# A change to a kernel

A Trainium2 kernel in Tile for eight cores. Each change is traced through the code before it is run; then its result is given, and at the end why.

## The inputs

From the reference program:

~~~python
kernel_name = 'mk_prb_d1_jaxref_r8_327a07'
_drawn_inputs = setup_float32
def setup_float32(seed: int=0):
    np.random.seed(seed)
    _w = jnp.asarray
    def _L0_attn_setup():
        import jax, jax.numpy as jnp
        import numpy as np
        D = 128
        K_LOW1 = D // 4
        K_LOW2 = D // 4
        def mix_precision_matmul(x, w):
            d = x.shape[-1]
            w1 = w[:K_LOW1]
            wh = w[K_LOW1:d - K_LOW2]
            w2 = w[d - K_LOW2:]
            y1 = jnp.matmul(x[..., :K_LOW1].astype(jnp.float16), w1.astype(jnp.float16)).astype(jnp.float32)
            yh = jnp.matmul(x[..., K_LOW1:d - K_LOW2], wh)
            y2 = jnp.matmul(x[..., d - K_LOW2:].astype(jnp.float16), w2.astype(jnp.float16)).astype(jnp.float32)
            return y1 + yh + y2
        key = jax.random.key(0)
        k1, k2, k3, k4 = jax.random.split(key, 4)
        B, N, d = (8, 256, D)
        x = jax.random.normal(k1, (B, N, d), dtype=jnp.float32)
        weight_qkv = jax.random.normal(k2, (d, 3 * d), dtype=jnp.float32) * d ** (-0.5)
        out_w = jax.random.normal(k3, (d, d), dtype=jnp.float32) * d ** (-0.5)
        out_b = jax.random.normal(k4, (d,), dtype=jnp.float32) * 0.01
        return {'x': x, 'weight_qkv': weight_qkv, 'out_w': out_w, 'out_b': out_b}
    _L0_attn_in = _L0_attn_setup()
    def _L0_ffn_setup():
        import jax, jax.numpy as jnp
        import numpy as np
        B, T = (2, 256)
        D_MODEL, D_HIDDEN = (128, 256)
        N_EXPERTS, TOP_K = (8, 2)
        N_TOKENS = B * T
        CAPACITY = 2 * N_TOKENS * TOP_K // N_EXPERTS
        key = jax.random.key(0)
        k_x, k_rw, k_w, k_v, k_o = jax.random.split(key, 5)
        x = jax.random.normal(k_x, (B, T, D_MODEL), jnp.float32)
        router_w = jax.random.normal(k_rw, (N_EXPERTS, D_MODEL), jnp.float32) * D_MODEL ** (-0.5)
        router_b = jnp.zeros((N_EXPERTS,), jnp.float32)
        W = jax.random.normal(k_w, (N_EXPERTS, D_MODEL, D_HIDDEN), jnp.float32) * D_MODEL ** (-0.5)
        V = jax.random.normal(k_v, (N_EXPERTS, D_MODEL, D_HIDDEN), jnp.float32) * D_MODEL ** (-0.5)
        W_out = jax.random.normal(k_o, (N_EXPERTS, D_HIDDEN, D_MODEL), jnp.float32) * D_HIDDEN ** (-0.5)
        return {'x': x, 'router_w': router_w, 'router_b': router_b, 'W': W, 'V': V, 'W_out': W_out}
    _L0_ffn_in = _L0_ffn_setup()
    _d = {'L0_attn_x': _L0_attn_in['x'], 'L0_attn_weight_qkv': _L0_attn_in['weight_qkv'], 'L0_attn_out_w': _L0_attn_in['out_w'], 'L0_attn_out_b': _L0_attn_in['out_b'], 'L0_ffn_router_w': _L0_ffn_in['router_w'], 'L0_ffn_router_b': _L0_ffn_in['router_b'], 'L0_ffn_W': _L0_ffn_in['W'], 'L0_ffn_V': _L0_ffn_in['V'], 'L0_ffn_W_out': _L0_ffn_in['W_out']}
    _x0 = _d['L0_attn_x']
    _d['L0_attn_x'] = jax.random.normal(jax.random.fold_in(jax.random.key(0), 1), (4, 1024, 128), dtype=_x0.dtype)
    del _x0
    return _d
def setup_float32(seed=0):
    import zlib
    import numpy as np
    out = dict(_drawn_inputs(seed))
    spreads = {'L0_ffn_router_b': (0.0, 0.1)}
    factors = {'L0_attn_out_b': 5.679}
    for name, (base, spread) in spreads.items():
        noise = np.random.default_rng([zlib.crc32(name.encode()), seed]).standard_normal(out[name].shape)
        drawn = base * np.exp(spread * noise) if base else spread * noise
        out[name] = jnp.asarray(drawn.astype(out[name].dtype))
    for name, factor in factors.items():
        out[name] = (out[name] * factor).astype(out[name].dtype)
    return out
def setup_inputs():
    return {k: jnp.asarray(v).astype(jnp.bfloat16) for k, v in setup_float32(0).items()}
~~~

## The kernel

This version passes the check below.

~~~python
from contextlib import ExitStack
from concourse import mybir
import concourse.bass as bass
A = mybir.AluOpType
AF = mybir.ActivationFunctionType
X = mybir.AxisListType.X
ET = mybir.EngineType
BF = mybir.dt.bfloat16
F32 = mybir.dt.float32
I32 = mybir.dt.int32
I16 = mybir.dt.int16
U16 = mybir.dt.uint16
ALL = [list(range(8))]
def input_shard_spec():
    e = ("core_a", "core_b", "hbm")
    return {
        "L0_attn_x": (("core_a", "core_b"), None, None),
        "L0_ffn_W": (e, None, None),
        "L0_ffn_V": (e, None, None),
        "L0_ffn_W_out": (e, None, None),
    }
def kernel(tc, ins, outs):
    nc = tc.nc
    xf = ins["L0_attn_x"].rearrange("b t d -> (b t) d")
    out = outs[0].rearrange("b t d -> (b t) d")
    xd = nc.dram_tensor("xn_rows", [4096, 144], I16)
    nc.scalar.preload_act_table_set("natural_log_exp_and_others")
    with tc.manual_schedule(engines={ET.PE, ET.Activation, ET.DVE, ET.Pool}), tc.sbuf_pool(name="sb", bufs=1) as sb, tc.psum_pool(name="ps", bufs=1) as ps, ExitStack() as stack:
        def S(shape, dtype=BF, name=None, **k):
            return sb.tile(shape, dtype, name=name, **k)
        def P(shape, dtype, name, tag, bufs):
            return ps.tile(shape, dtype, name=name, tag=tag, bufs=bufs)
        MTp = S([128, 192], name="MTp")
        MT = MTp[:, 32:64]
        MR = S([128, 8, 16], F32, name="MR")
        TL = S([128, 8, 2], F32, name="TL")
        YAs = [S([128, 8, 128], name=f"YA{h}") for h in range(2)]
        every = S([128, 8, 4, 128], name="every")
        nc.vector.memset(MTp[:], 0.0)
        cc = stack.enter_context(
            tc.collective(
                replica_groups=ALL,
                shared_outs=[MT, MR[:], TL[:], YAs[0][:], YAs[1][:], every[:], xd[:, :]],
                sems=13,
            )
        )
        sems = iter(list(cc.sems))
        def send(dst, src, acquire, **kw):
            recv = next(sems)
            inc = cc.remote_dma_broadcast_einops(dst, src, remote_sem=recv, **kw)
            cc.wait_inc(recv, inc, acquire=[acquire])
        x_sb = S([128, 8, 128], name="x_sb")
        xv = xf[:, :].rearrange("(j p) d -> p j d", p=128)
        nc.sync.dma_start(out=x_sb[:], in_=xv)
        rw_sb = S([128, 128], name="rw_sb")
        rb_bc = S([128, 8], name="rb_bc")
        wqkv = S([128, 384], name="wqkv")
        ow = S([128, 128], name="ow")
        w_e = S([128, 2, 256], name="w_e")
        wo_e = S([128, 2, 128], name="wo_e")
        nc.vector.memset(rw_sb[:], 0.0)
        nc.scalar.dma_start(out=rw_sb[0:8, :], in_=ins["L0_ffn_router_w"][:, :])
        nc.scalar.dma_start(out=rb_bc[:], in_=ins["L0_ffn_router_b"][:].partition_broadcast(128))
        nc.scalar.dma_start(out=wqkv[:], in_=ins["L0_attn_weight_qkv"][:, :])
        nc.scalar.dma_start(out=ow[:], in_=ins["L0_attn_out_w"][:, :])
        pid = nc.sync.partition_id()
        x_q = S([128, 4, 128], name="x_q")
        nc.sync.dma_start(out=w_e[:, 0, :], in_=ins["L0_ffn_W"][0, :, :])
        nc.sync.dma_start(out=w_e[:, 1, :], in_=ins["L0_ffn_V"][0, :, :])
        nc.sync.dma_start(out=wo_e[:], in_=ins["L0_ffn_W_out"][0, :, :].rearrange("(h p) d -> p h d", p=128))
        nc.sync.dma_start(out=x_q[:], in_=xf[bass.ds((pid % 2) * 512, 512), :].rearrange("(p i) d -> p i d", i=4))
        Wvo = S([128, 128], name="Wvo")
        nc.sync.dma_start(out=Wvo[127:128, :], in_=ins["L0_attn_out_b"][:].unsqueeze(0))
        def xo(off, j):
            return x_sb[:, bass.ds(off + j, 1), :].rearrange("p a d -> p (a d)")
        def xs(off, j):
            return x_sb[:, bass.ds(4 - off + j, 1), :].rearrange("p a d -> p (a d)")
        ident = S([128, 128], name="ident")
        U = S([128, 128], name="U")
        SL = S([128, 128], name="SL")
        ones = S([128, 128], name="ones")
        nc.vector.memset(ones[:], 1.0)
        eps = S([128, 1], F32, name="eps")
        nc.vector.memset(eps[:], 1e-5)
        xnT = S([128, 8, 128], name="xnT")
        nc.vector.memset(xnT[:].bitcast(I32), 0x3F803F80)
        NM = S([128, 4, 128], name="NM")
        nc.vector.memset(NM[:], 0.0)
        p_t = nc.tensor.partition_id()
        o_t = nc.tensor.snap((p_t % 2) * 4)
        p_v = nc.vector.partition_id()
        o_v = nc.vector.snap((p_v % 2) * 4)
        p_a = nc.scalar.partition_id()
        o_a = nc.scalar.snap((p_a % 2) * 4)
        nc.gpsimd.affine_select(
            out=ident[:], in_=ones[:], compare_op=A.is_equal, fill=0.0, base=0, pattern=[[-1, 128]], channel_multiplier=1
        )
        last = S([128, 128], name="last")
        nc.gpsimd.affine_select(
            out=last[:], in_=ones[:], compare_op=A.is_equal, fill=0.0, base=-127, pattern=[[0, 128]], channel_multiplier=1
        )
        Rm = S([128, 128], name="Rm")
        nc.vector.tensor_tensor(Rm[:], ident[:], last[:], A.subtract)
        it32 = S([128, 2, 2], I32, name="it32")
        itf = S([128, 1], F32, name="itf")
        nc.gpsimd.iota(it32[:, 0, :], pattern=[[0, 2]], base=0, channel_multiplier=1)
        p_g = nc.gpsimd.partition_id()
        o_g = nc.gpsimd.snap((p_g % 2) * 4)
        io8 = S([128, 2, 8, 4], U16, name="io8")
        nc.gpsimd.iota(io8[:], pattern=[[0, 2], [1, 8], [0, 4]], base=0, channel_multiplier=0)
        CS = S([128, 128], name="CS")
        nc.gpsimd.memset(CS[:, 0:1], 0.0)
        nc.gpsimd.memset(CS[:, 32:128], 4.0)
        nc.gpsimd.affine_select(
            out=U[:], in_=ones[:], compare_op=A.is_ge, fill=0.0, base=0, pattern=[[1, 128]], channel_multiplier=-1
        )
        nc.gpsimd.affine_select(
            out=SL[:], in_=ones[:], compare_op=A.is_gt, fill=0.0, base=0, pattern=[[-1, 128]], channel_multiplier=1
        )
        io256 = S([128, 256], BF, name="io256")
        nc.gpsimd.iota(io256[:], pattern=[[1, 256]], base=0, channel_multiplier=0, allow_small_or_imprecise_dtypes=True)
        iop = S([128, 2], F32, name="iop")
        nc.gpsimd.iota(iop[:], pattern=[[128, 2]], base=0, channel_multiplier=1, allow_small_or_imprecise_dtypes=True)
        shift = S([128, 8], F32, name="shift")
        nc.gpsimd.iota(shift[:], pattern=[[-512, 8]], base=-3072, channel_multiplier=0, allow_small_or_imprecise_dtypes=True)
        Dsb = S([128, 130], name="Dsb")
        nc.gpsimd.memset(Dsb[:, 129:130], 128.0)
        Vs = S([128, 8, 132], name="Vs")
        nc.gpsimd.memset(Vs[:, :, 128:129], 1.0)
        xg = S([128, 2, 144], I16, name="xg")
        nc.gpsimd.memset(xg[:], 0.0)
        ioq = S([128, 4, 128], I16, name="ioq")
        nc.gpsimd.iota(ioq[:], pattern=[[1, 4], [4, 128]], base=0, channel_multiplier=0)
        nc.vector.tensor_scalar(it32[:, 1, 0:1], it32[:, 0, 0:1], 3, None, A.bitwise_and)
        nc.vector.tensor_scalar(itf[:], it32[:, 1, 0:1], 0.0, None, A.is_equal)
        nc.vector.tensor_scalar(Dsb[:, 128:129], itf[:], -3968.0, 1024.0, A.mult, A.add)
        def warm(n, tag="s", bufs=2):
            w_ps = P([128, 4, 128], F32, f"warm{len(warms)}", tag, bufs)
            warms.append(w_ps)
            for _ in range(n):
                nc.tensor.matmul(
                    w_ps[:], lhsT=ones[:], rhs=ones[:].unsqueeze(1).to_broadcast([128, 4, 128]), start=True, stop=True
                )
        warms = []
        warm(4)
        st = S([128, 4, 6], F32, name="st")
        mr = S([128, 4, 4], F32, name="mr")
        lnv = S([128, 4], F32, name="lnv")
        nmean = S([128, 4], F32, name="nmean")
        for j in range(4):
            nc.vector.bn_stats(st[:, j, :], xo(o_v, j))
        for j in range(4):
            nc.vector.bn_aggr(mr[:, j, 0:2], st[:, j, :])
        xt_ps = P([128, 4, 128], BF, "xt_ps", "st", 2)
        for j in range(4):
            nc.tensor.transpose(xt_ps[:, j, :], xo(o_t, j), ident[:])
        xT = S([128, 4, 128], name="xT")
        nc.scalar.copy(xT[:], xt_ps[:])
        rwt_ps = P([128, 128], BF, "rwt_ps", "pv", 1)
        nc.tensor.transpose(rwt_ps[:], rw_sb[:], ident[:])
        warm(2)
        rwT = S([128, 8], name="rwT")
        nc.scalar.copy(rwT[:], rwt_ps[:, 0:8])
        nc.scalar.activation(lnv[:], mr[:, :, 1], AF.Ln, bias=eps[:, 0:1])
        nc.scalar.activation(mr[:, :, 2], lnv[:], AF.Exp, scale=-0.5)
        nc.scalar.preload_act_table_set("exp_and_others")
        nc.vector.tensor_scalar(nmean[:], mr[:, :, 0], -1.0, None, A.mult)
        nc.gpsimd.tensor_tensor(mr[:, :, 3], nmean[:], mr[:, :, 2], A.mult)
        send(MR[:], mr[:].rearrange("p j k -> p (j k)"), MR[:], repeat="R p f -> S p R f")
        sw_ps = P([128, 8], F32, "sw_ps", "s", 2)
        nc.tensor.matmul(sw_ps[:], lhsT=ones[:], rhs=rwT[:], start=True, stop=True)
        lg_ps = P([128, 4, 8], F32, "lg_ps", "m", 1)
        for j in range(4):
            nc.tensor.matmul(lg_ps[:, j, :], lhsT=xT[:, j, :], rhs=rwT[:], start=True, stop=True)
        t0 = S([128, 4, 8], F32, name="t0")
        dl = S([128, 4, 8], F32, name="dl")
        nc.vector.tensor_tensor(
            t0[:], sw_ps[:].unsqueeze(1).to_broadcast([128, 4, 8]), mr[:, :, 0].unsqueeze(2).to_broadcast([128, 4, 8]), A.mult
        )
        nc.vector.tensor_tensor(dl[:], lg_ps[:, 0:4, :], t0[:], A.subtract)
        xr = S([128, 4, 144], I16, name="xr")
        mx = S([128, 4, 8], F32, name="mx")
        mi = S([128, 4, 8], U16, name="mi")
        def lg(j):
            return xr[:, j, 128:144].bitcast(F32)
        def xn(j):
            return xr[:, j, 0:128].bitcast(BF)
        nc.vector.tensor_tensor(dl[:], dl[:], mr[:, :, 2].unsqueeze(2).to_broadcast([128, 4, 8]), A.mult)
        nc.vector.tensor_tensor(
            xr[:, :, 128:144].bitcast(F32), dl[:], rb_bc[:].unsqueeze(1).to_broadcast([128, 4, 8]), A.add
        )
        for j in range(4):
            nc.vector.max(mx[:, j, :], lg(j))
        for j in range(4):
            nc.vector.max_index(mi[:, j, :], mx[:, j, :], lg(j))
        eq = S([128, 2, 8, 4], name="eq")
        nc.vector.tensor_tensor(
            eq[:].rearrange("p k e j -> p e k j"),
            io8[:].rearrange("p k e j -> p e k j"),
            mi[:, :, 0:2].rearrange("p j k -> p k j").unsqueeze(1).to_broadcast([128, 8, 2, 4]),
            A.is_equal,
        )
        mask = S([128, 8, 4], name="mask")
        nc.vector.tensor_tensor(mask[:], eq[:, 0, :, :], eq[:, 1, :, :], A.add)
        xdv = xd[:, :].rearrange("(j r p) d -> j r p d", j=4, r=8)
        def send_row(j):
            dst = xdv[j].rearrange("r p d -> p r d")
            send(dst, xr[:, j, :], dst, repeat="R p f -> S p R f")
        for j in (0, 3):
            nc.gpsimd.tensor_scalar(xn(j), xo(o_g, j), mr[:, j, 2:3], mr[:, j, 3:4], A.mult, A.add)
        send_row(0)
        send(MT, mask[:].rearrange("p e j -> p (e j)"), MT, rearrange="R p (S j) -> S p (R j)")
        wt_ps = P([128, 4, 128], F32, "wt_ps", "st", 2)
        for k in range(3):
            nc.tensor.matmul(wt_ps[:, k, :], lhsT=wqkv[:, 128 * k : 128 * k + 128], rhs=Rm[:], start=True, stop=True)
        nc.tensor.matmul(wt_ps[:, 3, :], lhsT=ow[:], rhs=ident[:], start=True, stop=True)
        warm(2)
        wT = S([128, 4, 128], name="wT")
        nc.scalar.copy(wT[:], wt_ps[:])
        for j in range(1, 3):
            nc.scalar.activation(xn(j), xo(o_a, j), AF.Identity, bias=mr[:, j, 3:4], scale=mr[:, j, 2:3])
        for j in range(1, 4):
            send_row(j)
        fold_ps = P([128, 2, 128], F32, "fold_ps", "pv", 1)
        nc.tensor.matmul(fold_ps[:, 0, :], lhsT=wT[:, 0, :], rhs=wT[:, 1, :], start=True, stop=True)
        nc.tensor.matmul(fold_ps[:, 1, :], lhsT=wT[:, 2, :], rhs=wT[:, 3, :], start=True, stop=True)
        warm(3)
        Aw = S([128, 128], name="Aw")
        nc.scalar.mul(Aw[:], fold_ps[:, 0, :], 128.0 ** -0.5)
        nc.scalar.copy(Wvo[0:127, :], fold_ps[0:127, 1, :])
        xno_ps = P([128, 4, 128], BF, "xno_ps", "st", 2)
        for j in range(4):
            nc.tensor.transpose(xno_ps[:, j, :], xn(j), ident[:])
        nc.scalar.copy(xnT[0:127, 0:4, :], xno_ps[0:127, :, :])
        qT = S([128, 4, 128], name="qT")
        xsn = S([128, 4, 128], name="xsn")
        MRr = MR[:].rearrange("p (b h) f -> p b h f", h=2)
        def mrs(pp, j, k):
            return MRr[:, bass.ds(pp // 2, 1), bass.ds(1 - pp % 2, 1), 4 * j + k : 4 * j + k + 1].rearrange(
                "p a b c -> p (a b c)"
            )
        for j in range(2):
            nc.vector.tensor_scalar(xsn[:, j, :], xs(o_v, j), mrs(p_v, j, 2), mrs(p_v, j, 3), A.mult, A.add)
        for j in range(2, 4):
            nc.gpsimd.tensor_scalar(xsn[:, j, :], xs(o_g, j), mrs(p_g, j, 2), mrs(p_g, j, 3), A.mult, A.add)
        nc.vector.tensor_tensor_scan(CS[:, 1:32], ones[:, 0:31], MT[:, 0:31], 0.0, A.mult, A.add)
        rps = P([128, 512], F32, "rps", "m", 1)
        nc.tensor.matmul(rps[:, 128:129], lhsT=CS[:], rhs=ones[:, 0:1], start=True, stop=True)
        nc.tensor.matmul(rps[:, 0:128], lhsT=MTp[:, 32:160], rhs=U[:], start=True, stop=False)
        nc.tensor.matmul(rps[:, 0:128], lhsT=MTp[:, 31:159], rhs=SL[:], start=False, stop=True)
        G = S([128, 256], name="G")
        nc.vector.tensor_scalar(G[:], io256[:], rps[:, 128:129], None, A.is_ge)
        nc.scalar.copy(Dsb[:, 0:128], rps[:, 0:128])
        q_ps = P([128, 512], F32, "q_ps", "s", 2)
        nc.tensor.matmul(q_ps[:], lhsT=Aw[:], rhs=xnT[:, 0:4, :].rearrange("p j t -> p (j t)"), start=True, stop=True)
        nc.scalar.copy(qT[:], q_ps[:].rearrange("p (t i) -> p i t", i=4))
        cps = [P([128, 130], F32, f"cps{h}", ("pv", "m")[h], 1) for h in range(2)]
        for h in range(2):
            nc.tensor.matmul(cps[h][:], lhsT=G[:, 128 * h : 128 * h + 128], rhs=Dsb[:], start=True, stop=True)
        xns_ps = P([128, 4, 128], BF, "xns_ps", "st", 2)
        for j in range(4):
            nc.tensor.transpose(xns_ps[:, j, :], xsn[:, j, :], ident[:])
        nc.scalar.copy(xnT[0:127, 4:8, :], xns_ps[0:127, :, :])
        warm(1)
        tin = S([128, 2], F32, name="tin")
        tok = S([128, 2], F32, name="tok")
        rowi = S([128, 2], I32, name="rowi")
        junk = S([128, 2, 128], name="junk")
        for h in range(2):
            nc.vector.tensor_scalar(
                junk[:, h, :], cps[h][:, 0:128], iop[:, h : h + 1], 2944.0, A.is_le, A.add, accum_out=tin[:, h : h + 1]
            )
            nc.vector.tensor_tensor(rowi[:, h : h + 1], tin[:, h : h + 1], cps[h][:, 128:129], A.add)
            nc.gpsimd.indirect_dma_start(
                out=xg[:, h, :],
                out_offset=None,
                in_=xd[:, :],
                in_offset=bass.IndirectOffsetOnAxis(ap=rowi[:, h : h + 1], axis=0),
                bounds_check=4095,
                oob_is_err=False,
            )
        for h in range(2):
            nc.vector.tensor_tensor(tok[:, h : h + 1], tin[:, h : h + 1], cps[h][:, 129:130], A.add)
        tl = S([128, 8, 2], F32, name="tl")
        nc.vector.tensor_tensor(
            tl[:], tok[:].unsqueeze(1).to_broadcast([128, 8, 2]), shift[:].unsqueeze(2).to_broadcast([128, 8, 2]), A.add
        )
        send(TL[:].rearrange("p r j -> p (r j)"), tl[:].rearrange("p e j -> p (e j)"), TL[:], rearrange="R p (S j) -> S p (R j)")
        Soh = S([128, 8, 2, 512], name="Soh")
        ioqf = ioq[:].rearrange("p i t -> p (i t)")
        def onehot(eng, e, h):
            eng.tensor_scalar(Soh[:, e, h, :], ioqf, TL[:, e, h : h + 1], None, A.is_equal)
        def values(g):
            v_ps = P([128, 4, 128], F32, f"v_ps{g}", "st", 2)
            for j in range(4):
                nc.tensor.matmul(v_ps[:, j, :], lhsT=xnT[:, 4 * g + j, :], rhs=Wvo[:], start=True, stop=True)
            nc.scalar.copy(Vs[:, 4 * g : 4 * g + 4, 0:128], v_ps[:])
        att = S([128, 4, 128], F32, name="att")
        rinv = S([128, 4], F32, name="rinv")
        sps, qms, PTs, pvs = {}, {}, {}, {}
        def scores(i):
            s_ps = P([128, 1024], F32, f"s_ps{i}", "s", 2)
            for g in range(2):
                nc.tensor.matmul(
                    s_ps[:, 512 * g : 512 * g + 512],
                    lhsT=qT[:, i, :],
                    rhs=xnT[:, 4 * g : 4 * g + 4, :].rearrange("p j t -> p (j t)"),
                    start=True,
                    stop=True,
                )
            sps[i] = s_ps
            nc.vector.tensor_reduce(NM[:, i, 127:128], s_ps[:], axis=X, op=A.max, negate=True)
        def qm(i):
            q = P([128, 128], F32, f"qm_ps{i}", "m", 1)[:]
            nc.tensor.matmul(q, lhsT=ident[:], rhs=qT[:, i, :], start=True, stop=False)
            nc.tensor.matmul(q, lhsT=NM[:, i, :], rhs=ident[:], start=False, stop=True)
            qms[i] = S([128, 128], name=f"qm{i}")
            nc.scalar.copy(qms[i][:], q)
        sts = {}
        def pm(i, g):
            st_ps = sts[i, g] = P([128, 4, 128], F32, f"st_ps{i}{g}", "st", 2)
            for j in range(4):
                nc.tensor.matmul(st_ps[:, j, :], lhsT=xnT[:, 4 * g + j, :], rhs=qms[i][:], start=True, stop=True)
        def px(i, g):
            if g == 0:
                PTs[i] = S([128, 8, 128], name=f"PT{i}", tag="PT", bufs=2)
            nc.scalar.activation(PTs[i][:, 4 * g : 4 * g + 4, :], sts[i, g][:], AF.Exp)
        def pv(i):
            pvs[i] = P([128, 129], F32, f"pv_ps{i}", "pv", 1)
            for j in range(8):
                nc.tensor.matmul(pvs[i][:], lhsT=PTs[i][:, j, :], rhs=Vs[:, j, 0:129], start=(j == 0), stop=(j == 7))
        def attm(i):
            nc.vector.reciprocal(rinv[:, i : i + 1], pvs[i][:, 128:129])
            nc.vector.tensor_scalar(att[:, i, :], pvs[i][:, 0:128], rinv[:, i : i + 1], None, A.mult)
        Ys = [S([128, 128], name=f"Y{h}") for h in range(2)]
        exs, xgTs, hTs, ths = {}, {}, {}, {}
        gmx = [S([128, 8], F32, name=f"gmx{h}") for h in range(2)]
        gs = [S([128, 4], F32, name=f"gs{h}") for h in range(2)]
        def ex_tr(h):
            ex = exs[h] = P([128, 1024], F32, f"ex{h}", "s", 2)
            xgt_ps = ex[:, 512:576].bitcast(BF)
            nc.tensor.transpose(xgt_ps, xg[:, h, 0:128].bitcast(BF), ident[:])
            xgTs[h] = S([128, 128], name=f"xgT{h}")
            nc.scalar.copy(xgTs[h][:], xgt_ps)
        def ex_ab(h):
            for k in (1, 0):
                for c in range(2):
                    nc.tensor.matmul(
                        exs[h][:, 256 * k + 128 * c : 256 * k + 128 * c + 128],
                        lhsT=w_e[:, k, 128 * c : 128 * c + 128],
                        rhs=xgTs[h][:],
                        start=True,
                        stop=True,
                    )
        def gz(h):
            lgs = xg[:, h, 128:144].bitcast(F32)
            nc.vector.max(gmx[h][:], lgs)
            nc.vector.tensor_tensor(gs[h][:, 0:1], gmx[h][:, 0:1], gmx[h][:, 1:2], A.add)
        def tz(h):
            lgs = xg[:, h, 128:144].bitcast(F32)
            nc.scalar.activation(gs[h][:, 2:3], gs[h][:, 0:1], AF.Tanh, scale=-0.5, bias=lgs[:, bass.ds(p_a, 1)])
        def wz(h):
            nc.vector.tensor_scalar(gs[h][:, 3:4], gs[h][:, 2:3], 0.5, 0.5, A.mult, A.add)
        def ex_t(h):
            ths[h] = S([128, 256], F32, name=f"th{h}")
            nc.scalar.activation(ths[h][:], exs[h][:, 256:512], AF.Tanh, scale=0.5)
        def ex_h(h):
            gb = S([128, 256], F32, name=f"gb{h}")
            nc.vector.scalar_tensor_tensor(gb[:], ths[h][:], 1.0, exs[h][:, 256:512], A.add, A.mult)
            hTs[h] = S([128, 2, 128], name=f"hT{h}")
            nc.vector.scalar_tensor_tensor(
                hTs[h][:].rearrange("p c s -> p (c s)"), gb[:], 0.5, exs[h][:, 0:256], A.mult, A.mult
            )
        def ex_y(h):
            y_ps = exs[h][:, 640:768]
            for c in range(2):
                nc.tensor.matmul(y_ps, lhsT=hTs[h][:, c, :], rhs=wo_e[:, c, :], start=(c == 0), stop=(c == 1))
            nc.scalar.mul(Ys[h][:], y_ps, gs[h][:, 3:4])
            send(YAs[h][:], Ys[h][:], YAs[h][:], repeat="R p f -> S p R f")
        mps = []
        def base():
            for k in range(2):
                mm = P([128, 1024], F32, f"m_ps{k}", "s", 2)
                mps.extend([mm[:, 0:128], mm[:, 512:640]])
            for i in range(4):
                nc.tensor.matmul(mps[i], lhsT=ident[:], rhs=x_q[:, i, :], start=True, stop=False)
        def comb(e, h):
            for i in range(4):
                nc.tensor.matmul(
                    mps[i],
                    lhsT=Soh[:, e, h, 128 * i : 128 * i + 128],
                    rhs=YAs[h][:, e, :],
                    start=False,
                    stop=(h == 1 and e == 7),
                )
        def comb1(i):
            for e in range(8):
                nc.tensor.matmul(
                    mps[i],
                    lhsT=Soh[:, e, 1, 128 * i : 128 * i + 128],
                    rhs=YAs[1][:, e, :],
                    start=False,
                    stop=(e == 7),
                )
        res = S([128, 4, 128], name="res")
        outr = out.rearrange("(r p i) d -> p r i d", r=8, i=4)
        def finish(i):
            nc.vector.tensor_tensor(res[:, i, :], mps[i], att[:, i, :], A.add)
            send(every[:, :, i, :], res[:, i, :], every[:, :, i, :], repeat="R p f -> S p R f")
            if i % 2:
                nc.sync.dma_start(out=outr[:, :, i - 1 : i + 1, :], in_=every[:, :, i - 1 : i + 1, :])
        values(0)
        scores(0)
        values(1)
        scores(1)
        qm(0)
        scores(2)
        pm(0, 0)
        pm(0, 1)
        px(0, 0)
        qm(1)
        scores(3)
        onehot(nc.gpsimd, 0, 0)
        onehot(nc.gpsimd, 1, 0)
        onehot(nc.gpsimd, 2, 0)
        px(0, 1)
        pm(1, 0)
        ex_tr(0)
        px(1, 0)
        qm(2)
        pm(1, 1)
        ex_ab(0)
        gz(0)
        ex_t(0)
        pv(0)
        ex_tr(1)
        attm(0)
        px(1, 1)
        pm(2, 0)
        qm(3)
        gz(1)
        ex_h(0)
        ex_ab(1)
        tz(0)
        wz(0)
        ex_t(1)
        ex_y(0)
        onehot(nc.vector, 3, 0)
        px(2, 0)
        tz(1)
        pv(1)
        ex_h(1)
        wz(1)
        pm(2, 1)
        px(2, 1)
        onehot(nc.vector, 4, 0)
        pm(3, 0)
        ex_y(1)
        attm(1)
        onehot(nc.vector, 5, 0)
        onehot(nc.vector, 6, 0)
        px(3, 0)
        pm(3, 1)
        pv(2)
        px(3, 1)
        onehot(nc.vector, 7, 0)
        onehot(nc.gpsimd, 0, 1)
        onehot(nc.gpsimd, 1, 1)
        attm(2)
        base()
        comb(0, 0)
        comb(1, 0)
        comb(2, 0)
        comb(3, 0)
        pv(3)
        onehot(nc.vector, 2, 1)
        onehot(nc.vector, 3, 1)
        attm(3)
        comb(4, 0)
        comb(5, 0)
        comb(6, 0)
        comb(7, 0)
        onehot(nc.vector, 4, 1)
        onehot(nc.vector, 5, 1)
        onehot(nc.vector, 6, 1)
        onehot(nc.vector, 7, 1)
        comb1(0)
        finish(0)
        comb1(1)
        finish(1)
        comb1(2)
        finish(2)
        comb1(3)
        finish(3)
~~~

## The check

Each version is built for the chip and then run in the instruction-level simulator with its race detector on. The run must end, and the outputs must be finite and agree with the reference within bounds. A version can fail by a data race, a semaphore race, a deadlock, NaN or inf, wrong values, a read of memory that it has not written, or a refusal by the build. The simulator fills memory that was never written with NaN and refuses most reads of bytes that still belong to an earlier tile. Tile gives a tile its slot at its first write; tiles of one tag take their slots in the order in which the code first writes them, while other ready work may be reordered; a deadlock over slots is found when the kernel is built. The race detector takes semaphore waits and drains, with what follows from them, as order. Queue order serves between TensorE's matmuls and transposes, except in the row-tile case below; on another engine it does not order a compute instruction's write after an earlier compute instruction's read, whatever the distance. It also counts as data races, when nothing orders them, two engines on one PSUM bank and 32-partition quadrant, reads included; two matmuls from different row tiles of one tiling mode into one bank and quadrant; and two Pool instructions in which different Q7 cores both read or both write the same 16 partitions, the cores being counted from each operand's start partition. A wait on an engine's compute instruction covers its earlier compute instructions. Most reads of SBUF or PSUM bytes last written under another tensor's name are refused, padding included.

## Change 1, to the kernel above

~~~diff
--- before.py
+++ after.py
@@ -1,6 +1,8 @@
 from contextlib import ExitStack
 from concourse import mybir
 import concourse.bass as bass
+from concourse.libnrt import PhysicalAddress
+from concourse.replica_groups import get_dma_mask_from_physical, logical_to_physical_core_id
 A = mybir.AluOpType
 AF = mybir.ActivationFunctionType
 X = mybir.AxisListType.X
@@ -379,9 +381,8 @@
             send(YAs[h][:], Ys[h][:], YAs[h][:], repeat="R p f -> S p R f")
         mps = []
         def base():
-            for k in range(2):
-                mm = P([128, 1024], F32, f"m_ps{k}", "s", 2)
-                mps.extend([mm[:, 0:128], mm[:, 512:640]])
+            mm = [P([128, 1024], F32, f"m_ps{k}", "s", 2) for k in range(2)]
+            mps.extend(mm[i % 2][:, 512 * (i // 2) : 512 * (i // 2) + 128] for i in range(4))
             for i in range(4):
                 nc.tensor.matmul(mps[i], lhsT=ident[:], rhs=x_q[:, i, :], start=True, stop=False)
         def comb(e, h):
@@ -406,8 +407,25 @@
         outr = out.rearrange("(r p i) d -> p r i d", r=8, i=4)
         def finish(i):
             nc.vector.tensor_tensor(res[:, i, :], mps[i], att[:, i, :], A.add)
-            send(every[:, :, i, :], res[:, i, :], every[:, :, i, :], repeat="R p f -> S p R f")
-            if i % 2:
+        def ship():
+            recvs = [next(sems) for _ in range(4)]
+            for arm in tc.SwitchCoreId([ET.Pool]):
+                rank = arm.logical % 8
+                home = logical_to_physical_core_id(arm.logical - rank, arm.node_id_4)
+                pa = PhysicalAddress.from_phys(home, node_id=arm.node_id_4)
+                mask = get_dma_mask_from_physical(arm.pa.phys, home) & get_dma_mask_from_physical(home, home ^ 4)
+                for i in range(4):
+                    cc.remote_dma(
+                        every[:, rank, i, :],
+                        res[:, i, :],
+                        remote_sem=recvs[i],
+                        pid=pa.pnc,
+                        routing_id=pa.rid,
+                        dma_engine_mask=mask,
+                    )
+                    if rank == 0:
+                        cc.wait_inc(recvs[i], 8 * mask.bit_count(), acquire=[every[:, :, i, :]])
+            for i in (1, 3):
                 nc.sync.dma_start(out=outr[:, :, i - 1 : i + 1, :], in_=every[:, :, i - 1 : i + 1, :])
         values(0)
         scores(0)
@@ -492,3 +510,4 @@
         finish(2)
         comb1(3)
         finish(3)
+        ship()
~~~

### Trace

1. The hunks, in order.
 - Imports: `PhysicalAddress`, `get_dma_mask_from_physical` and `logical_to_physical_core_id`. No memory is touched.
 - `base()`: both `m_ps` tiles (tag "s", bufs 2) are now made first, and `mps[i]` becomes `mm[i % 2][:, 512 * (i // 2) : ... + 128]`.
 - `finish(i)`: keeps the add into `res[:, i, :]`; loses its `send` of `every` and the output DMA.
 - `ship()`: new. It takes four semaphores and has one Pool arm per core. In each arm, four `cc.remote_dma` copies go from `res` to `every[:, rank, i, :]`, and `cc.wait_inc` appears only under `if rank == 0`. Two `nc.sync.dma_start` calls follow outside the switch.
 - Tail: `ship()` runs after `finish(3)`.

2. PSUM layout. A `[128, 1024]` F32 tile is 4096 bytes per partition, which is two 2 KiB banks. The new map is `mps[0]` = mm0 bank 0, `mps[1]` = mm1 bank 0, `mps[2]` = mm0 bank 1 and `mps[3]` = mm1 bank 1. Offsets 0 and 512 in fp32 are bank starts, and each 128-column group has a bank to itself. The Trainium skill's PSUM page says a first matmul clears the written-bits over a whole bank in the written quadrants. Each bank gets one `start=True`, from `base()`, so no group clears another. Closed.

3. Slot order on tag "s". Do the two tiles still meet their slots in an order that can be built? `base()` writes i=0 into mm0 and then i=1 into mm1, so first writes run m_ps0, m_ps1 as before. The tiles ahead are `ex0` and `ex1`. Their last readers are `ex_h` and the `nc.scalar.mul(Ys[h][:], y_ps, ...)` of `ex_y`, both written before `base()`. No later "s" tile is needed. The second write moves one matmul earlier, which adds no cycle.

4. Bank overlap at the end. `finish(0)` has DVE read mm0 bank 0 while TensorE may run `comb1(1)` in mm1 bank 0, another physical bank. `finish(1)` reads mm1 bank 0 against `comb1(2)` in mm0 bank 1. `finish(2)` reads mm0 bank 1 against `comb1(3)` in mm1 bank 1. Adjacent pairs always differ in tile, so a collision is even further off than before.

5. Semaphore count. `sems=13`. Uses in order: MR 1, row 0 1, MT 1, rows 1 to 3 3, TL 1, YA0 and YA1 2, total 9. `ship()` takes 4, giving 13. The iterator is not exhausted, and each transfer index i has its own semaphore.

6. Source of the shipment. `res[:, i, :]` is written by DVE in `finish(i)` for i = 0..3 before the arms in code order. The Pool arms read all four, and Tile places the DVE-to-DMA waits. `res[:, i, :]` is SBUF bf16 `[128, 128]`, and `every[:, rank, i, :]` has the same shape and dtype. DMA between SBUFs is legal. Closed for shape and memory.

7. Destination. For an arm with logical id 5, rank is 5 and `home` is the physical id of logical 0. `pid=pa.pnc` and `routing_id=pa.rid` address that core. So core 5 writes columns `every[:, 5, i, :]` in core 0's SBUF. Core 0 writes `every[:, 0, i, :]` in its own. After all eight arms, core 0 holds all 8 x 4 slices for 128 partitions, and each slice is named once.

8. Wait value on core 0. The wait asks for `8 * mask.bit_count()`, with mask taken in the home arm. Do all senders have equally many bits? Every mask is ANDed with `get_dma_mask_from_physical(home, home ^ 4)`, which bounds them to one set. Whether each sender's own mask contains that set lies in a function whose body is not printed, nor is the rule by which `cc.remote_dma` counts its increments. Not decidable from these lines; no finding rests on it.

9. Core 0's output. The Sync DMAs read `every[:, :, 0:2, :]` and then `every[:, :, 2:4, :]`. On core 0 the acquires under `rank == 0` name `every[:, :, i, :]` for each i, so reads come behind the full counts. The data there is complete if step 8 holds.

10. Cores 1 to 7. Who writes `every` in their SBUF? The removed `send(every[:, :, i, :], ...)` used `repeat="R p f -> S p R f"`, which delivered each core's rows to every core, and its wait ran on every core. The replacement sends only to `home`. No `memset` covers `every`; the only early memset near it is `MTp`. The earlier collectives write MT, MR, TL, YAs and xd, not `every`. So on core 3, for instance, all 8 x 4 x 128 elements of `every` per partition are never written in the run.

11. Do those cores skip the read? The loop `for i in (1, 3): nc.sync.dma_start(out=outr[...], in_=every[...])` stands outside the `for arm` body, with no branch on the core. All eight cores run it. The switch names only `ET.Pool`, so it does not gate Sync. On core 3 no `wait_inc` exists either, so nothing holds the DMA for data. It reads 2 x 8 x 128 bf16 per partition of never-written memory and puts it in that core's `out`.

12. Could the read be harmless? `outs[0]` has no entry in `input_shard_spec`, and the passing version wrote the full output from every core. Which cores' outputs are compared is not printed. If only core 0's is, values there can be right. The read of unwritten bytes on cores 1 to 7 still happens on every schedule, and the simulator fills such bytes with NaN.

13. Weighing. The PSUM regrouping and the semaphore count hold. The unequal-mask question stays open, as a possible hang or early wait. The certain event is step 11: seven cores store an `every` nobody wrote. It should be met as a read of never-written memory, with NaN in their outputs as the close neighbour. A pass remains possible only if reads on those cores go unexamined and core 0's result alone counts. The forecast is failure by an unwritten read.

Verdict before the run: it reads memory that it has not written, or goes out of bounds (chance of passing: 30 in 100).

### Result

The version read memory that it had not written, or went out of bounds.

~~~text
concourse.bass_interp.WorkerFailure: Worker process crashed during simulation: 2 (exit code 1), 3 (exit code 1), 4 (exit code 1), 5 (exit code 1), 6 (exit code 1), 7 (exit code 1), 8 (exit code 1)
Worker 2 raised RuntimeError: Attempt to read data for sbuf tensor every_108 (id: 11) accessed memory that's uninitialized
(The other workers' errors are in this exception's `raised`, and on stderr.)
~~~

## Trying a fix

Steps 10 and 11 hold: workers 2 to 8, likely cores 1 to 7, read uninitialized `every_108`. The store must run only where `ship()` delivers, so it moves into the `rank == 0` arm; the switch names only `ET.Pool`, hence `nc.gpsimd`.

~~~diff
--- before.py
+++ after.py
@@ -426,6 +426,7 @@
                     if rank == 0:
                         cc.wait_inc(recvs[i], 8 * mask.bit_count(), acquire=[every[:, :, i, :]])
-            for i in (1, 3):
-                nc.sync.dma_start(out=outr[:, :, i - 1 : i + 1, :], in_=every[:, :, i - 1 : i + 1, :])
+                if rank == 0:
+                    for i in (1, 3):
+                        nc.gpsimd.dma_start(out=outr[:, :, i - 1 : i + 1, :], in_=every[:, :, i - 1 : i + 1, :])
         values(0)
         scores(0)
~~~

No core but the home then reads `every`. In the home arm both stores follow all four sends and depend on that arm's announced counts, so no cycle arises. Three risks remain: whether only the home core's `out` is compared, whether every sender's mask has the bits that `8 * mask.bit_count()` assumes, and whether a plain Pool DMA builds inside an arm. The first two weigh most, yet a pass is more likely than not. Chance of passing: 66 in 100.

The patched version passed the check.

The pass confirms that storing from the home core alone satisfies the check; the patched version was not run on a chip. The patch cures the fault: cores 1 to 7 no longer read `every`. It gives up the Sync queue for the two stores, and those cores leave `out` unwritten. "Steps 10 and 11 hold" is too broad: step 11's "nothing holds the DMA for data" overlooks the padded wait.

## Why change 1 failed

The rule is the check's: most reads of unwritten memory are refused, and so is this DMA's read of `every`. In the passing kernel the `repeat=` push of every core filled `every` on all eight, so an ungated store was safe. On a chip such cores would store whatever bytes their SBUF held. Whether that harms depends on which cores' `out` is used, and that is not printed.

The trace in hindsight. Steps 10 and 11 decided it.

Step 11 is wrong in one inference: that with no `wait_inc` in core 3's arm nothing holds the DMA. The Sync DMA follows the join, so on core 3 it waits for the padded largest count. It is right that this is no wait for data, since no data arrives there.

The recount of step 5 holds: 9 earlier uses plus 4 make 13.

The patched version's pass closes step 8 in the simulator, as the mask counts there meet the wait. It also bears on step 12: cores 1 to 7 stored nothing in `out` and the check still passed, so likely their outputs were not compared. Steps 8 and 12 rested on unprinted lines.

To carry over. When an all-core broadcast becomes a send to one core, check that every later read of the destination buffer is limited to that core or finds bytes written there in another way, since a padded wait on the others delivers no bytes.
